# A change to a kernel

A Trainium2 kernel in raw Bass. Each change is traced through the code before it is run; then its result is given, and at the end why.

## The inputs

From the reference program:

~~~python
kernel_name = 'mk_prb_d2_jaxref_r8_b79b87'
~~~

The reference program's inputs, by name, type and shape:

~~~text
L0_attn_x: float32 [2, 2048, 256]
L0_attn_norm1_w: float32 [256]
L0_attn_wq: float32 [256, 128]
L0_attn_wk: float32 [256, 128]
L0_attn_wv: float32 [256, 256]
L0_attn_gk_w1: float32 [256, 16]
L0_attn_gk_w2: float32 [16, 128]
L0_attn_gk_b: float32 [128]
L0_attn_wg: float32 [256, 256]
L0_attn_gnorm_w: float32 [32]
L0_attn_wo: float32 [256, 256]
L0_attn_ffn_norm_w: float32 [256]
L0_attn_w_gate: float32 [256, 704]
L0_attn_w_up: float32 [256, 704]
L0_attn_w_down: float32 [704, 256]
L0_ffn_gate_w: float32 [14, 256]
L0_ffn_cls_w: float32 [14, 256]
L0_ffn_extra_scale: float32 [14]
L0_ffn_extra_bias: float32 [14]
L0_ffn_wg: float32 [14, 176, 256]
L0_ffn_wu: float32 [14, 176, 256]
L0_ffn_wd: float32 [14, 256, 176]
L0_ffn_sg: float32 [352, 256]
L0_ffn_su: float32 [352, 256]
L0_ffn_sd: float32 [256, 352]
L1_attn_norm_w: float32 [256]
L1_attn_in_proj_w: float32 [6448, 256]
L1_attn_conv_w: float32 [3072, 4]
L1_attn_conv_b: float32 [3072]
L1_attn_dt_bias: float32 [48]
L1_attn_A_log: float32 [48]
L1_attn_D_param: float32 [48]
L1_attn_inner_norm_w: float32 [3072]
L1_attn_out_proj_w: float32 [256, 3072]
L1_attn_conv_state: float32 [1, 3072, 3]
L1_attn_ssm_state: float32 [1, 48, 128, 64]
L1_ffn_router_w: float32 [256, 16]
L1_ffn_gate_w: float32 [16, 256, 96]
L1_ffn_up_w: float32 [16, 256, 96]
L1_ffn_down_w: float32 [16, 96, 256]
~~~

## The kernel

This version passes the check below. Parts that the changes do not touch are left out, as marked.

~~~python
from contextlib import ExitStack
import concourse.bass as bass
from concourse import mybir
F32 = mybir.dt.float32
F32R = mybir.dt.float32r
U32 = mybir.dt.uint32
I32 = mybir.dt.int32
ACT = mybir.ActivationFunctionType
ALU = mybir.AluOpType
AX = mybir.AxisListType
P = 128
B, T, D = 2, 2048, 256
KD = D // P
TS = 512
NS = T // TS
NJ = TS // P
# ... lines 17 to 20 left out
E0, NE = 14, 16
IN0, SH0, IN1 = 176, 352, 96
NB, NB1 = 80, 48
HM, PH, NST = 48, 64, 128
# ... lines 25 to 63 left out
    act.activation(out, x, ACT.Ln, bias=eps).then_inc(ph[name + "_ln"], 1)
    need(act, ph, **{name + "_ln": 1})
    act.activation(out, out, ACT.Exp, scale=-0.5).then_inc(ph[name], 1)
def program(nc, xT, table, gla_w, gla_wo, wbc, moe0, ffn0, moe1, mamba, a_dram, outT):
    ctx = ExitStack()
    with ctx:
# ... lines 70 to 73 left out
        bank = ctx.enter_context(nc.psum_tensor("bank", [P, 8, TS], F32))
        tab = sb("tab", [P, TABLE_W])
        def col(name):
            a, b = _cols[name]
            return tab[:, a:b]
# ... lines 79 to 84 left out
        down_drams = (nc.dram_tensor("down0_scratch", (2, IN0 // 2, E0, D), F32, kind="Internal").ap(),
                      nc.dram_tensor("down1_scratch", (IN1, NE, D), F32, kind="Internal").ap())
# ... lines 87 to 98 left out
        ea_drams = tuple(nc.dram_tensor(f"ea_scratch{b}", (HM, T), F32, kind="Internal").ap() for b in range(B))
        dec_dram = nc.dram_tensor("dec_scratch", (B * NS * HM * NJ,), F32, kind="Internal").ap()
        f_dram = nc.dram_tensor("f_scratch", (B * NS, 2, P, KD, TS), F32, kind="Internal").ap()
        ffn_dram = nc.dram_tensor("ffn_split", (ffn0.shape[0] + -(-SH0 // P), P, 2 * MLP_W), F32, kind="Internal").ap()
        acc_dram = nc.dram_tensor("acc_scratch", (B, P, KD, T), F32, kind="Internal").ap()
# ... lines 104 to 113 left out
        st = {n: sb(n, shape) for n, shape in (
            ("b_tok", [P, B * T // P, NST]),
            ("c_feat", [P, B * T]),
            ("cb", [P, B * T // P, P]),
            ("a_tok", [P, B * T // P, HM]),
            ("w_tok", [P, B * T // P, HM]))}
# ... lines 120 to 167 left out
    dve.tensor_scalar(out["expert"], numbers[:, 0], float(E - 1), 0.0, ALU.min, ALU.add).then_inc(p, 1)
# ... lines 169 to 180 left out
    dve.tensor_copy(out["place"], found[:]).then_inc(p, 1)
PLACE_OPS = 30
def layer0(nc, pool, bank, xT, gla_w, gla_wo, ffn0, m_dram, ffn_dram, wi_dram, wo_dram, acc_dram, moe0, moe1, down_drams, rows_dram,
           sorted_dram, disp, swdge, col, colk):
    G = B * NS
# ... lines 186 to 188 left out
    NG = G * NJ
    MLP, RF = MLP_W, 3
    with ExitStack() as own:
        def sb(name, shape, dt=F32):
            return own.enter_context(nc.sbuf_tensor("l0_" + name, shape, dt))
# ... lines 194 to 196 left out
        small = sb("small", [P, 2])
        x = sb("x", [P, KD, TS])
        zeros = sb("zeros", [P, D])
        ph = Phase(nc, pool)
# ... lines 201 to 222 left out
        xc, sq = sb("xc", [P, KD, TS]), sb("sq", [P, KD, TS])
        ln = sb("ln", [P, 2, TS])
        r2 = sb("r2", [P, TS])
        xn = sb("xn", [P, 3, KD, TS])
        base = sb("base", [P, 3, KD, TS])
        h = sb("h", [P, KD, TS])
        h_hi, h_lo = sb("h_hi", [P, KD, TS], F32R), sb("h_lo", [P, KD, TS], F32R)
        rt = router_tiles(sb, "rt0_")
        v = sb("v", [P, 2, NJ, D])
        sgate = sb("sgate", [P, 2, KD, TS])
        g_l, g_m, cum, rest, eb, enb = (sb(n, [P, TS]) for n in ("g_l", "g_m", "cum", "rest", "eb", "enb"))
# ... lines 234 to 239 left out
        one_all, pick_all, comb_all = (sb(n, [P, NG, E0]) for n in ("one_all", "pick_all", "comb_all"))
# ... lines 241 to 245 left out
        x_tok = xo[:].rearrange("p k t -> p (k t)").rearrange("p (j d) -> p j d", d=D)
        og_hi, og_lo = sb("og_hi", [P, KD, TS], F32R), sb("og_lo", [P, KD, TS], F32R)
        y = sb("y", [P, KD, TS])
        f_hi, f_lo = sb("f_hi0", [P, KD, TS], F32R), sb("f_lo0", [P, KD, TS], F32R)
# ... lines 250 to 253 left out
        ph = Phase(nc, pool)
# ... lines 255 to 257 left out
        def done(eng, name, g, per=1):
            if g >= 0:
                eng.wait_ge(ph[name], (g + 1) * per)
        def has(g):
            return 0 <= g < G
        def both(a):
            return a.unsqueeze(1).broadcast_to([P, KD, TS])
# ... lines 265 to 268 left out
        def at(g):
            return g // NS, slice(g % NS * TS, (g % NS + 1) * TS)
# ... lines 271 to 282 left out
        BEATS = range(-1, G + 2)
# ... lines 284 to 526 left out
                def variance(a):
                    done(pe, "sq", a)
                    for k in range(KD):
                        i = pe.matmul(bank[:, 2, :], col("mean"), sq[:, k, :], start=k == 0, stop=k == KD - 1)
                    i.then_inc(ph["var"], 1)
# ... lines 532 to 777 left out
                        pl.tensor_tensor(base[:, a % 3], x[:], xn[:, a % 3], ALU.add).then_inc(ph["base"], 1)
# ... lines 779 to 840 left out
                    dve.tensor_tensor(xn[:, a % 3], xc[:], both(ln[:, 1, :]), ALU.mult).then_inc(ph["xn"], 1)
# ... lines 842 to 854 left out
                    dve.tensor_tensor(f_lo[:], y[:], f_hi[:].bitcast(F32), ALU.subtract).then_inc(ph["f_lo"], 1)
                def wide(t):
                    return t.broadcast_to([P, NJ, E0])
# ... lines 858 to 860 left out
                    dve.scalar_tensor_tensor(rt["one"][:, :, 0:E0], rt["gate"][:], 1.0, lg[:, :, E0:2 * E0],
                                             ALU.add, ALU.mult).then_inc(ph["gated"], 1)
                    done(dve, "gated", a)
                    dve.scalar_tensor_tensor(rt["lg"][:, :, 0:E0], rt["one"][:, :, 0:E0], 0.5, lg[:, :, 0:E0],
                                             ALU.mult, ALU.mult).then_inc(ph["lg"], 1)
# ... lines 866 to 871 left out
                    dve.tensor_tensor(rt["sh"][:, :, 0:E0], rt["bi"][:, :, 0:E0], wide(rt["m"][:, :, 0:1]), ALU.subtract)\
# ... lines 873 to 879 left out
                    dve.tensor_tensor(rt["pr"][:, :, 0:E0], rt["ex"][:, :, 0:E0], wide(rt["m"][:, :, 2:3]), ALU.mult)\
# ... lines 881 to 884 left out
                    dve.tensor_tensor(rt["sh"][:, :, 0:E0], rt["pr"][:, :, 0:E0],
                                      col("scale0").unsqueeze(1).broadcast_to([P, NJ, E0]), ALU.mult).then_inc(ph["scaled"], 1)
# ... lines 887 to 901 left out
                    dve.tensor_tensor(pick, pick, one, ALU.add).then_inc(ph["pick"], 1)
                    done(dve, "pick", a)
                    done(dve, "scaled", a)
                    dve.scalar_tensor_tensor(comb, rt["sh"][:, :, 0:E0], 1.0, pick, ALU.add, ALU.mult).then_inc(ph["comb"], 1)
# ... lines 906 to 982 left out
                    dve.tensor_tensor(base[:, c % 3], bank[:, 0:2, :], base[:, c % 3], ALU.add).then_inc(ph["acc"], 1)
                def centre(a):
                    done(dve, "mean", a)
                    dve.tensor_tensor(xc[:], x[:], both(bank[:, 2, :]), ALU.subtract).then_inc(ph["xc"], 1)
# ... lines 987 to 1061 left out
def experts(nc, pool, bank, moe0, down_dram, sorted_dram, out_dram, disp, swdge, col):
# ... lines 1063 to 1065 left out
    with ExitStack() as own:
# ... lines 1067 to 1114 left out
        with ExitStack() as blocks:
# ... lines 1116 to 1121 left out
            XT, UG, HT, OUT = 0, 2, 4, 6
            ph = Phase(nc, pool)
            def done(eng, name, n):
                if n >= 0:
                    eng.wait_ge(ph[name], n + 1)
            def has(n):
                return 0 <= n < NB
# ... lines 1129 to 1131 left out
            with nc.Block(no_gpsimd_drain=True) as block:
# ... lines 1133 to 1150 left out
                def _(pe):
# ... lines 1152 to 1188 left out
                    for k in BEATS:
# ... lines 1190 to 1193 left out
                        if has(k + 1):
                            _, v = nc.values_load_multi_w_load_instructions(disp["expert"][0:1, k + 1:k + 2],
# ... lines 1196 to 1202 left out
                def _(act):
# ... lines 1204 to 1232 left out
                def _(dve):
# ... lines 1234 to 1257 left out
def front(nc, pool, bank, wbc, acc_dram, rows_out, sorted_dram, f_dram, a_drams, ea_drams, dec_dram, disp, disp1, swdge,
          st, x_all, col, colk):
    G = B * NS
    NG = NS * NJ
    with ExitStack() as own:
        def sb(name, shape, dt=F32):
            return own.enter_context(nc.sbuf_tensor("fr_" + name, shape, dt))
        w_hi, w_lo = sb("bc_hi", [P, KD, D], F32R), sb("bc_lo", [P, KD, D], F32R)
        neg_a, small = sb("neg_a", [HM, 2]), sb("small", [P, 1])
        zeros = sb("zeros", [P, D])
        ph = Phase(nc, pool)
        with nc.sbuf_tensor("fr_bc_raw", [P, KD, D], F32) as w_raw, nc.Block(no_gpsimd_drain=True) as block:
            @block.sync
            def _(sp):
# ... lines 1272 to 1274 left out
            def _(act):
                act.activation(neg_a[:, 0:1], col("A_log")[0:HM], ACT.Exp).then_inc(ph["exp"], 1)
            @block.vector
            def _(dve):
# ... lines 1279 to 1287 left out
        RA = 3
        acc = sb("acc", [P, RA, KD, TS])
        ring = sb("ring", [P, 2, NJ, 2, D])
        z = sb("z", [P, NJ, D])
        xc, sq = sb("xc", [P, KD, TS]), sb("sq", [P, KD, TS])
        ln = sb("ln", [P, 2, TS])
        xn = sb("xn", [P, 2, KD, TS])
        hm = sb("hm", [P, KD, TS])
        f_hi, f_lo = sb("f_hi", [P, KD, TS], F32R), sb("f_lo", [P, KD, TS], F32R)
        b_feat = sb("b_feat", [P, TS])
        q = sb("dt_q", [HM, 12, TS])
        absz, ez, u, lnu, d, corr, ru, mx, dt, adt, a_log, rest = (q[:, i, :] for i in range(12))
        ends = sb("dt_ends", [HM, NJ])
        rt = router_tiles(sb, "rt_")
        one_all, pick_all, comb_all = (sb(n, [P, G * NJ, NE]) for n in ("one_all", "pick_all", "comb_all"))
        count, numbers, found = sb("count", [P, 5, NE]), sb("numbers", [P, 2, NB1]), sb("found", [P, 2, NG])
        ph = Phase(nc, pool)
        def done(eng, name, g, per=1):
            if g >= 0:
                eng.wait_ge(ph[name], (g + 1) * per)
        def has(g):
            return 0 <= g < G
        def at(g):
            return g // NS, slice(g % NS * TS, (g % NS + 1) * TS)
        def both(t):
            return t.unsqueeze(1).broadcast_to([P, KD, TS])
        def groups(g):
            return slice(g * NJ, (g + 1) * NJ)
# ... lines 1316 to 1324 stand in the diff
                def fetch(g):
                    bb, ts = at(g)
                    if g >= RA:
                        sp.wait_ge(ph[f"kept{g % RA}"], g // RA * 16)
                    sp.dma_start(acc[:, g % RA], acc_dram[bb, :, :, ts]).then_inc(ph[f"acc{g % RA}"], 16)
                fetch(0)
                n = sorted_dram.shape[0] // 4
                for i in range(4):
# ... lines 1333 to 1348 stand in the diff
                        sp.dma_start(dec_dram[c * (HM * NJ):(c + 1) * (HM * NJ)].rearrange("(h j) -> h j", h=HM),
                                     ends[:]).then_inc(ph["a_out"], 16)
                done(sp, "f_kept", G - 1, 32)
                done(sp, "a_out", G - 1, 48)
                for r in range(RA):
                    sp.wait_ge(ph[f"kept{r}"], ((G - 1 - r) // RA + 1) * 16)
# ... lines 1355 to 1361 stand in the diff
                            i = pe.transpose(bank[:, k, j * P:(j + 1) * P], z[:, j, k * P:(k + 1) * P], col("ident"))
                    i.then_inc(ph["turned"], 1)
                def steps(c):
                    done(pe, "hm", c, KD)
                    done(pe, "mx", c - 1)
                    done(pe, "absz", c - 1)
                    for k in range(KD):
                        i = pe.matmul(bank[0:HM, 6, :], colk("wdt")[:, k, :], hm[:, k, :], start=k == 0, stop=k == KD - 1)
                    i.then_inc(ph["dt_ps"], 1)
                def logits(c):
# ... lines 1372 to 1377 left out
                    i.then_inc(ph["logits"], 1)
                def mean(a):
# ... lines 1380 to 1383 left out
                    i.then_inc(ph["mean"], 1)
                def variance(a):
                    done(pe, "sq", a)
                    for k in range(KD):
                        i = pe.matmul(bank[:, 2, :], col("mean"), sq[:, k, :], start=k == 0, stop=k == KD - 1)
                    i.then_inc(ph["var"], 1)
                def project(c):
                    done(pe, "f_lo", c)
                    done(pe, "cb", c - 1)
                    done(pe, "c_feat", c - 1)
                    for m in range(2):
                        for k in range(KD):
                            cs = slice(m * P, m * P + P)
                            i = mm3(pe, bank[:, 4 + m, :], (w_hi[:, k, cs], w_lo[:, k, cs]),
# ... lines 1398 to 1404 stand in the diff
                            i = pe.transpose(bank[:, j // 2, o:o + P], xn[:, c % 2, k, j * P:(j + 1) * P], col("ident"))
                    i.then_inc(ph["xt"], 1)
# ... lines 1407 to 1414 stand in the diff
                def scores(c):
                    done(pe, "c_feat", c)
                    for j in range(NJ):
                        o = c * TS + j * P
                        i = pe.matmul(bank[:, 4, j * P:(j + 1) * P], b_feat[:, j * P:(j + 1) * P],
                                      st["c_feat"][:, o:o + P], start=True, stop=True)
                    i.then_inc(ph["cb_ps"], 1)
                def tokens(c):
                    done(pe, "wend", c)
                    done(pe, "lg", min(c + 1, G - 1))
                    for m, src in ((0, a_log), (1, rest)):
                        for j in range(NJ):
                            o = 64 + (m * NJ + j) * HM
                            i = pe.transpose(bank[:, 3, o:o + HM], src[:, j * P:(j + 1) * P], col("ident")[0:HM, 0:HM])
                    i.then_inc(ph["at_ps"], 1)
                def ranks(bb):
                    done(pe, "comb", (bb + 1) * NS - 1)
                    done(pe, "b_tok", (bb + 1) * NS - 1)
                    n = NG * NE
                    pick = pick_all[:, bb * NG:(bb + 1) * NG, :].rearrange("p g e -> p (g e)")
# ... lines 1435 to 1441 stand in the diff
                        steps(c)
                        logits(c)
                    if has(a):
                        rows_turned(a)
                    if has(c - 1):
                        tokens(c - 1)
                    if has(c):
                        project(c)
                    if has(a):
# ... lines 1451 to 1470 stand in the diff
                            n = a * NJ + j
                            act.wait_ge(swdge[f"in{a % 2}{j}"], (a // 2 + 1) * 32)
                            act.activation(z[:, j], ring[:, a % 2, j, 0, :], ACT.Copy, scale=disp["weight"][:, 0, n:n + 1])\
# ... lines 1474 to 1483 stand in the diff
                        done(act, "at_ps", c - 1)
                        for m, n in ((0, "a_tok"), (1, "w_tok")):
# ... lines 1486 to 1513 stand in the diff
                        done(act, "bt_ps", c)
                        act.activation(st["b_tok"][:, groups(c), :].rearrange("p j n -> p (j n)"), bank[:, 7, :], ACT.Copy)\
                            .then_inc(ph["b_tok"], 1)
# ... lines 1517 to 1523 stand in the diff
            def _(pl):
                def gather(g):
                    done(pl, "z", g - 2, NJ)
                    for j in range(NJ):
                        n = g * NJ + j
                        if j >= 2:
                            pl.wait_ge(swdge[f"in{g % 2}{j - 2}"], (g // 2 + 1) * 32)
                        for c in range(2):
                            pl.indirect_dma_start(ring[:, g % 2, j, c, :], None, rows_out[:],
                                                  bass.IndirectOffsetOnAxis(ap=disp["place"][:, c, n:n + 1], axis=0))\
# ... lines 1534 to 1546 stand in the diff
                        done(pl, "x_tok", NS - 1)
                        for n in range(*SCATTER[k]):
                            for i in range(2):
                                m = 2 * n + i
                                if m >= 4:
                                    pl.wait_ge(swdge[f"sent0{m % 4}"], m // 4 * 16)
                                pl.indirect_dma_start(sorted_dram[:], bass.IndirectOffsetOnAxis(ap=disp1["place"][:, i, n:n + 1], axis=0),
                                                      x_all[:, n, :], None).then_inc(swdge[f"sent0{m % 4}"], 16)
# ... lines 1555 to 1561 stand in the diff
                            done(dve, "first", n)
# ... lines 1563 to 1656 stand in the diff
                    bb = routed(k + 1)
                    if bb is not None:
                        done(dve, "ranks", bb)
                        js = slice(bb * NG, (bb + 1) * NG)
                        spare = ring[:].rearrange("p a j c d -> p (a j c d)") if bb else \
# ... lines 1662 to 1669 left out
def experts1(nc, pool, bank, moe1, down_dram, sorted_dram, rows_out, acc_dram, disp1, swdge, x_all, col):
    G = B * NS
    NI = moe1.shape[0]
    GU, HH, Q = 2 * IN1, IN1, 8
    N = B * NB1
    NG = NS * NJ
    with ExitStack() as own:
# ... lines 1677 to 1681 left out
        with ExitStack() as setup:
# ... lines 1683 to 1691 left out
            def place(i):
# ... lines 1693 to 1695 left out
            with nc.Block(no_gpsimd_drain=True) as block:
                @block.sync
                def _(sp):
                    sp.wait_ge(swdge["ordered1"], NI * 16)
                    for h in range(2):
                        sp.dma_start(wd_raw[:, half(h)], down_dram[:, half(h)]).then_inc(ph[f"down{h}"], 16)
                        for i in range(h * RG // 2, (h + 1) * RG // 2):
                            sp.dma_start(place(i), moe1[i, :, 0:2 * KD * P]).then_inc(ph[f"raw{i}"], 16)
                    for i in range(RG, NI):
                        if (i - RG) % 4 == 0:
                            sp.wait_ge(ph["down_low"], (i - RG) // 4 + 1)
                        sp.dma_start(place(i), moe1[i, :, 0:2 * KD * P]).then_inc(ph[f"raw{i}"], 16)
                @block.scalar
                def _(act):
                    for i in range(NI):
                        if i in (0, RG // 2):
                            h = i // (RG // 2)
                            act.wait_ge(ph[f"down{h}"], 16)
                            act.activation(wd_hi[:, half(h)], wd_raw[:, half(h)], ACT.Copy).then_inc(ph["down_high"], 1)
                        act.wait_ge(ph[f"raw{i}"], 16)
                        for k in range(KD):
                            act.activation(columns(gu_hi, i, k), tile_of(i, k), ACT.Copy).then_inc(ph["high"], 1)
                @block.vector
                def _(dve):
# ... lines 1720 to 1735 left out
        acc = sb("acc", [P, 2, KD, TS])
        ring = x_all[:, 0:4 * NJ, :].rearrange("p (a j c) d -> p a j c d", a=2, c=2)
        z = x_all[:, 4 * NJ:5 * NJ, :]
        IN, UG, HT, OUT, SUM = 0, 2, 4, 5, 6
        ph = Phase(nc, pool)
        def done(eng, name, n, per=1):
            if n >= 0:
                eng.wait_ge(ph[name], (n + 1) * per)
        def has(n):
            return 0 <= n < N
        def rows(n):
            return slice(n * P, (n + 1) * P)
        def at(g):
            return g // NS, slice(g % NS * TS, (g % NS + 1) * TS)
        FIRST, EVERY = NB1 + 12, 8
        BEATS = range(-2, N + 3)
        def sent(eng, b):
            for r in range(4):
                eng.wait_ge(swdge[f"sent{b}{r}"], NG // 2 * 16)
# ... lines 1755 to 1757 left out
        with nc.Block(no_gpsimd_drain=True) as block:
            @block.sync
            def _(sp):
                def fetch(g):
                    bb, ts = at(g)
                    if g >= 2:
                        sp.wait_ge(ph[f"kept{g % 2}"], g // 2 * 16)
                    sp.dma_start(acc[:, g % 2], acc_dram[bb, :, :, ts]).then_inc(ph[f"acc{g % 2}"], 16)
                def keep(g):
                    bb, ts = at(g)
                    done(sp, "sum", g)
                    sp.dma_start(acc_dram[bb, :, :, ts], acc[:, g % 2]).then_inc(ph[f"kept{g % 2}"], 16)
# ... lines 1770 to 1789 left out
                    if g + 2 < G:
                        fetch(g + 2)
                for r in range(2):
# ... lines 1793 to 1799 stand in the diff
                    for k in range(KD):
                        i = pe.transpose(bank[:, IN + n % 2, k * P:(k + 1) * P], x[:, n % RX, k * P:(k + 1) * P], col("ident"))
                    i.then_inc(ph["xt"], 1)
# ... lines 1803 to 1828 left out
                def rows_turned(g):
# ... lines 1830 to 1834 left out
                    i.then_inc(ph["turned"], 1)
                for k in BEATS:
                    if has(k + 2):
# ... lines 1838 to 1847 stand in the diff
                        down(k - 2)
                    if slice_of(k - 1) is not None:
                        rows_turned(slice_of(k - 1))
# ... lines 1851 to 1853 left out
            def _(act):
# ... lines 1855 to 1859 left out
                def tanh(n):
                    done(act, "gu", n)
                    done(act, "gated", n - 2)
                    act.activation(th[:, n % 2], bank[:, UG + n % 2, 0:HH], ACT.Tanh, scale=0.5).then_inc(ph["th"], 1)
                def hidden_high(n):
                    done(act, "ht", n)
                    done(act, "out", n - 2)
                    act.activation(h_hi[:, n % 2], bank[0:HH, HT, 0:P], ACT.Copy, scale=0.5).then_inc(ph["h_hi"], 1)
                def out(n):
# ... lines 1869 to 1871 left out
                    act.activation(y[:, n % RO], bank[:, OUT, 0:D], ACT.Copy).then_inc(ph["y"], 1)
# ... lines 1873 to 1893 left out
            def _(pl):
# ... lines 1895 to 1918 left out
            def _(dve):
                def low(n):
                    done(dve, "x_hi", n)
                    dve.tensor_tensor(x_lo[:, n % 2].rearrange("p k t -> p (k t)"), bank[:, IN + n % 2, 0:D],
                                      x_hi[:, n % 2].rearrange("p k t -> p (k t)").bitcast(F32), ALU.subtract).then_inc(ph["x_lo"], 1)
# ... lines 1924 to 1960 left out
    t = {n: sb(tag + n, [P, NJ, NE]) for n in ("lg", "sh", "ex", "pr", "bi", "pick", "one")}
# ... lines 1962 to 1967 left out
def ssm(nc, pool, bank, m_dram, wi_dram, wo_dram, a_drams, ea_drams, dec_dram, acc_dram, f_dram, outT, st, vec_dram, swdge, col):
    with ExitStack() as own:
        def sb(name, shape, dt=F32):
            return own.enter_context(nc.sbuf_tensor(name, shape, dt))
        b_tok, c_feat, cb, a_tok, w_tok = (st[n] for n in ("b_tok", "c_feat", "cb", "a_tok", "w_tok"))
        G = B * NS
        N, R, HALF = G * NCT, 3, NCT // 2
# ... lines 1975 to 1977 left out
        ea = sb("ea", [P, R, TS])
# ... lines 1979 to 1988 left out
        x_tok, xd = sb("x_tok", [P, NJ, P]), sb("xd", [P, NJ, P])
# ... lines 1990 to 1995 left out
        acc = sb("acc", [P, KD, TS])
        X, Z, XT, INTRA, INTER, UPD, OUT = 1, 0, 2, 3, 4, 5, 6
        ph = Phase(nc, pool)
        def done(eng, name, g, per=1):
            if g >= 0:
                eng.wait_ge(ph[name], (g + 1) * per)
        def landed(eng, name, g, per=16):
            eng.wait_ge(ph[f"{name}{g % R}"], (g // R + 1) * per)
        def has(g):
            return 0 <= g < N
# ... lines 2006 to 2011 left out
        BEATS = range(N + 6)
# ... lines 2013 to 2082 left out
                def project(g, dst, m, name):
                    s = g // NCT
                    if g % NCT == 0:
                        pe.wait_ge(ph[f"f{s % 2}"], (s // 2 + 1) * 32)
                    for k in range(KD):
                        a = (2 * k + m) * P
                        i = mm3(pe, bank[:, dst, :], (wi[:, g % R, a:a + P], wi[:, g % R, MP_IN + a:MP_IN + a + P]),
                                (f[:, s % 2, 0, k, :], f[:, s % 2, 1, k, :]), k == 0, k == KD - 1)
                    i.then_inc(ph[name], 1)
# ... lines 2092 to 2100 left out
                def update(g):
                    done(pe, "xd", g)
                    done(pe, "state", g - 1, NJ)
                    for j in range(NJ):
                        i = pe.matmul(bank[:, UPD, chunk(j)], b_tok[:, g // NCT * NJ + j, :], xd[:, j, :],
                                      start=True, stop=True)
                    i.then_inc(ph["u"], 1)
# ... lines 2108 to 2355 left out
                    dve.tensor_tensor(o, o, yr[:].unsqueeze(1).broadcast_to([P, KD, TS]), ALU.mult).then_inc(ph["scaled"], 1)
# ... lines 2357 to 2386 left out
        a0, _ = _cols[name]
# ... lines 2388 to 2433 left out
    for routed, shared, down in (("wg", "sg", False), ("wu", "su", False), ("wd", "sd", True)):
# ... lines 2435 to 2460 left out
~~~

## The check

Each version is built for the chip and then run in the instruction-level simulator with its race detector on. The run must end, and the outputs must be finite and agree with the reference within bounds. A version can fail by a data race, a semaphore race, a deadlock, NaN or inf, wrong values, a read of memory that it has not written, or a refusal by the build. The simulator fills memory that was never written with NaN and refuses most reads of bytes that still belong to an earlier tile. The race detector takes semaphore waits and drains, with what follows from them, as order. Queue order serves between TensorE's matmuls and transposes, except in the row-tile case below; on another engine it does not order a compute instruction's write after an earlier compute instruction's read, whatever the distance. It also counts as data races, when nothing orders them, two engines on one PSUM bank and 32-partition quadrant, reads included; two matmuls from different row tiles of one tiling mode into one bank and quadrant; and two Pool instructions in which different Q7 cores both read or both write the same 16 partitions, the cores being counted from each operand's start partition. A wait on an engine's compute instruction covers its earlier compute instructions. Most reads of SBUF or PSUM bytes last written under another tensor's name are refused, padding included.

## Change 1, to the kernel above

~~~diff
--- before.py
+++ after.py
@@ -1316,9 +1316,9 @@
         def wide(t):
             return t.broadcast_to([P, NJ, NE])
         def routed(k):
-            return (k - 1) // NS - 1 if k > 1 and (k - 1) % NS == 0 else None
-        BEATS = range(G + 2)
-        SCATTER = {NS + 2: (0, 5), NS + 3: (5, 10), NS + 4: (10, NG)}
+            return (k - 2) // NS - 1 if k > 2 and (k - 2) % NS == 0 else None
+        BEATS = range(G + 3)
+        SCATTER = {NS + 3: (0, 5), NS + 4: (5, 10), NS + 5: (10, NG)}
         with nc.Block(no_gpsimd_drain=True) as block:
             @block.sync
             def _(sp):
@@ -1333,16 +1333,18 @@
                     sp.dma_start(sorted_dram[i * n:(i + 1) * n].rearrange("(p r) d -> p r d", p=P),
                                  zeros[:].unsqueeze(1).broadcast_to([P, n // P, D])).then_inc(ph["cleared"], 16)
                 for k in BEATS:
-                    a, c = k, k - 1
+                    a, b, c = k, k - 1, k - 2
                     if has(a + 1):
                         fetch(a + 1)
+                    if has(b):
+                        bb, ts = at(b)
+                        done(sp, "base", b)
+                        sp.dma_start(acc_dram[bb, :, :, ts], acc[:, b % RA]).then_inc(ph[f"kept{b % RA}"], 16)
+                        done(sp, "f_lo", b)
+                        sp.dma_start(f_dram[b, 0], f_hi[:].bitcast(F32)).then_inc(ph["f_kept"], 16)
+                        sp.dma_start(f_dram[b, 1], f_lo[:].bitcast(F32)).then_inc(ph["f_kept"], 16)
                     if has(c):
                         bb, ts = at(c)
-                        done(sp, "base", c)
-                        sp.dma_start(acc_dram[bb, :, :, ts], acc[:, c % RA]).then_inc(ph[f"kept{c % RA}"], 16)
-                        done(sp, "f_lo", c)
-                        sp.dma_start(f_dram[c, 0], f_hi[:].bitcast(F32)).then_inc(ph["f_kept"], 16)
-                        sp.dma_start(f_dram[c, 1], f_lo[:].bitcast(F32)).then_inc(ph["f_kept"], 16)
                         done(sp, "ea", c)
                         sp.dma_start(a_drams[bb][:, ts], a_log).then_inc(ph["a_out"], 16)
                         sp.dma_start(ea_drams[bb][:, ts], absz).then_inc(ph["a_out"], 16)
@@ -1355,7 +1357,7 @@
             @block.tensor
             def _(pe):
                 def rows_turned(a):
-                    done(pe, "x_tok", a - 2)
+                    done(pe, "x_tok", a - 3)
                     for j in range(NJ):
                         done(pe, "z", a * NJ + j)
                         for k in range(KD):
@@ -1398,7 +1400,7 @@
                                     (f_hi[:, k, :], f_lo[:, k, :]), k == 0, k == KD - 1)
                     i.then_inc(ph["bc_ps"], 1)
                 def token_rows(c):
-                    done(pe, "acc_sum", min(c + 1, G - 1))
+                    done(pe, "acc_sum", min(c + 2, G - 1))
                     for j in range(NJ):
                         for k in range(KD):
                             o = (j % 2) * D + k * P
@@ -1407,8 +1409,8 @@
                 def turn(c):
                     done(pe, "b_feat", c)
                     done(pe, "b_tok", c - 1)
-                    if routed(c + 1) is not None:
-                        done(pe, "place", routed(c + 1), PLACE_OPS)
+                    if routed(c + 2) is not None:
+                        done(pe, "place", routed(c + 2), PLACE_OPS)
                     for j in range(NJ):
                         i = pe.transpose(bank[:, 7, j * P:(j + 1) * P], b_feat[:, j * P:(j + 1) * P], col("ident"))
                     i.then_inc(ph["bt_ps"], 1)
@@ -1435,7 +1437,7 @@
                     pe.matmul(bank[:, 7, 0:n], col("causal128"), pick, start=True, stop=True)
                     pe.matmul(bank[:, 7, n:2 * n], col("mean"), pick, start=True, stop=True).then_inc(ph["ranks"], 1)
                 for k in BEATS:
-                    a, c = k, k - 1
+                    a, c = k, k - 2
                     if routed(k) is not None:
                         ranks(routed(k))
                     if has(c):
@@ -1451,20 +1453,14 @@
                         mean(a)
                     if has(c):
                         token_rows(c)
-                    if has(a):
-                        variance(a)
-                    if has(c):
                         turn(c)
                         scores(c)
+                    if has(a):
+                        variance(a)
             @block.scalar
             def _(act):
                 for k in BEATS:
-                    a, c = k, k - 1
-                    if has(c):
-                        done(act, "hm", c, KD)
-                        done(act, "bc_ps", c - 1)
-                        done(act, "f_kept", c - 1, 32)
-                        act.activation(f_hi[:], hm[:], ACT.Copy).then_inc(ph["f_hi"], 1)
+                    a, b, c = k, k - 1, k - 2
                     if has(a):
                         done(act, "turned", a - 1)
                         for j in range(NJ):
@@ -1474,10 +1470,27 @@
                                 .then_inc(ph["first"], 1)
                     if has(c):
                         done(act, "dt_ps", c)
-                        done(act, "a_out", c - 1, 48)
                         act.activation(absz, bank[0:HM, 6, :], ACT.Abs, bias=col("dt_bias")[0:HM]).then_inc(ph["absz"], 1)
                         done(act, "absz", c)
                         act.activation(ez, absz, ACT.Exp, scale=-1.0).then_inc(ph["ez"], 1)
+                    if has(b):
+                        done(act, "var", b)
+                        done(act, "hm", b - 1, KD)
+                        done(act, "xn", b - 1)
+                        act.activation(ln[:, 0, :], bank[:, 2, :], ACT.Ln, bias=small[:], scale=1.0 + 1e-5).then_inc(ph["rr_ln"], 1)
+                        act.activation(ln[:, 1, :], bank[:, 2, :], ACT.Ln, bias=col("eps5")).then_inc(ph["ln_out"], 1)
+                    if has(c):
+                        done(act, "u", c)
+                        act.activation(lnu, u, ACT.Ln).then_inc(ph["lnu"], 1)
+                    if has(b):
+                        done(act, "ln_out", b)
+                        act.activation(ln[:, 1, :], ln[:, 1, :], ACT.Exp, scale=-0.5).then_inc(ph["rstd"], 1)
+                        done(act, "rr_ln", b)
+                        act.activation(ln[:, 0, :], ln[:, 0, :], ACT.Exp, scale=-0.5).then_inc(ph["rr"], 1)
+                    if has(c):
+                        done(act, "lnu", c)
+                        done(act, "a_out", c - 1, 48)
+                        act.activation(ru, lnu, ACT.Exp, scale=-1.0).then_inc(ph["ru"], 1)
                         done(act, "shifted", c)
                         act.activation(rt["ex"][:], rt["sh"][:], ACT.Exp).then_inc(ph["rexp"], 1)
                     if has(c - 1):
@@ -1486,28 +1499,20 @@
                             i = act.activation(st[n][:, groups(c - 1), :].rearrange("p j h -> p (j h)"),
                                                bank[:, 3, 64 + m * NJ * HM:64 + (m + 1) * NJ * HM], ACT.Copy)
                         i.then_inc(ph["tok"], 1)
+                    if has(c):
+                        done(act, "bc_ps", c)
+                        act.activation(b_feat[:], bank[:, 4, :], ACT.Copy).then_inc(ph["b_feat"], 1)
+                        act.activation(st["c_feat"][:, c * TS:(c + 1) * TS], bank[:, 5, :], ACT.Copy).then_inc(ph["c_feat"], 1)
+                    if has(b):
+                        done(act, "hm", b, KD)
+                        done(act, "bc_ps", b - 1)
+                        done(act, "f_kept", b - 1, 32)
+                        act.activation(f_hi[:], hm[:], ACT.Copy).then_inc(ph["f_hi"], 1)
                     if has(a):
                         done(act, "xc", a)
                         done(act, "var", a - 1)
                         act.activation(sq[:], xc[:], ACT.Square).then_inc(ph["sq"], 1)
                     if has(c):
-                        done(act, "bc_ps", c)
-                        act.activation(b_feat[:], bank[:, 4, :], ACT.Copy).then_inc(ph["b_feat"], 1)
-                        act.activation(st["c_feat"][:, c * TS:(c + 1) * TS], bank[:, 5, :], ACT.Copy).then_inc(ph["c_feat"], 1)
-                        done(act, "u", c)
-                        act.activation(lnu, u, ACT.Ln).then_inc(ph["lnu"], 1)
-                    if has(a):
-                        done(act, "var", a)
-                        done(act, "hm", a - 1, KD)
-                        act.activation(ln[:, 0, :], bank[:, 2, :], ACT.Ln, bias=small[:], scale=1.0 + 1e-5).then_inc(ph["rr_ln"], 1)
-                        act.activation(ln[:, 1, :], bank[:, 2, :], ACT.Ln, bias=col("eps5")).then_inc(ph["ln_out"], 1)
-                        done(act, "ln_out", a)
-                        act.activation(ln[:, 1, :], ln[:, 1, :], ACT.Exp, scale=-0.5).then_inc(ph["rstd"], 1)
-                        done(act, "rr_ln", a)
-                        act.activation(ln[:, 0, :], ln[:, 0, :], ACT.Exp, scale=-0.5).then_inc(ph["rr"], 1)
-                    if has(c):
-                        done(act, "lnu", c)
-                        act.activation(ru, lnu, ACT.Exp, scale=-1.0).then_inc(ph["ru"], 1)
                         done(act, "xt", c)
                         act.activation(x_all[:, groups(c), :].rearrange("p (q j) d -> p q (j d)", q=2), bank[:, 0:2, :], ACT.Copy)\
                             .then_inc(ph["x_tok"], 1)
@@ -1517,7 +1522,7 @@
                         done(act, "a", c)
                         act.activation(ends[:], a_log[:, P - 1::P], ACT.Exp).then_inc(ph["ends"], 1)
                         done(act, "ends", c)
-                        act.activation(absz, a_log, ACT.Exp).then_inc(ph["ea"], 1)
+                        act.activation(ru, a_log, ACT.Exp).then_inc(ph["ea"], 1)
                         done(act, "rest", c)
                         act.activation(rest, rest, ACT.Exp).then_inc(ph["wend"], 1)
             @block.gpsimd
@@ -1534,13 +1539,13 @@
                                 .then_inc(swdge[f"in{g % 2}{j}"], 16)
                 gather(0)
                 for k in BEATS:
-                    a, c = k, k - 1
-                    if has(c):
-                        done(pl, "xn", c)
-                        done(pl, "xc", c)
-                        pl.tensor_tensor(acc[:, c % RA], acc[:, c % RA], xn[:, c % 2], ALU.add).then_inc(ph["base"], 1)
+                    a, b = k, k - 1
                     if has(a + 1):
                         gather(a + 1)
+                    if has(b):
+                        done(pl, "xn", b)
+                        done(pl, "xc", b)
+                        pl.tensor_tensor(acc[:, b % RA], acc[:, b % RA], xn[:, b % 2], ALU.add).then_inc(ph["base"], 1)
                     if k in SCATTER:
                         done(pl, "place", 0, PLACE_OPS)
                         done(pl, "cleared", 3, 16)
@@ -1555,7 +1560,7 @@
             @block.vector
             def _(dve):
                 for k in BEATS:
-                    a, c = k, k - 1
+                    a, b, c = k, k - 1, k - 2
                     if has(a):
                         for j in range(NJ):
                             n = a * NJ + j
@@ -1563,94 +1568,97 @@
                             dve.scalar_tensor_tensor(z[:, j], ring[:, a % 2, j, 1, :], disp["weight"][:, 1, n:n + 1], z[:, j],
                                                      ALU.mult, ALU.add).then_inc(ph["z"], 1)
                     if has(c):
-                        done(dve, "logits", c)
-                        dve.tensor_copy(rt["lg"][:], bank[:, 3, 0:NJ * NE].rearrange("p (j e) -> p j e", j=NJ)).then_inc(ph["lg"], 1)
-                        done(dve, "f_hi", c)
-                        dve.tensor_tensor(f_lo[:], hm[:], f_hi[:].bitcast(F32), ALU.subtract).then_inc(ph["f_lo"], 1)
-                        done(dve, "lg", c)
-                        dve.tensor_reduce(rt["m"][:, :, 0:1], rt["lg"][:], AX.X, ALU.max).then_inc(ph["rmax"], 1)
-                        done(dve, "rmax", c)
-                        dve.tensor_tensor(rt["sh"][:], rt["lg"][:], wide(rt["m"][:, :, 0:1]), ALU.subtract).then_inc(ph["shifted"], 1)
-                    if has(a):
-                        dve.wait_ge(ph[f"acc{a % RA}"], (a // RA + 1) * 16)
-                        done(dve, "turned", a)
-                        dve.tensor_tensor(acc[:, a % RA], bank[:, 0:KD, :], acc[:, a % RA], ALU.add).then_inc(ph["acc_sum"], 1)
-                    if has(c):
                         done(dve, "dt_ps", c)
                         done(dve, "absz", c)
                         dve.tensor_scalar(mx, bank[0:HM, 6, :], col("dt_bias")[0:HM], 0.0, ALU.add, ALU.max).then_inc(ph["mx"], 1)
                         done(dve, "ez", c)
                         dve.tensor_scalar_add(u, ez, 1.0).then_inc(ph["u"], 1)
-                    if has(a):
-                        done(dve, "mean", a)
-                        dve.tensor_tensor(xc[:], acc[:, a % RA], both(bank[:, 2, :]), ALU.subtract).then_inc(ph["xc"], 1)
-                    if has(c):
+                        done(dve, "logits", c)
+                        dve.tensor_copy(rt["lg"][:], bank[:, 3, 0:NJ * NE].rearrange("p (j e) -> p j e", j=NJ)).then_inc(ph["lg"], 1)
                         done(dve, "u", c)
                         dve.tensor_scalar_add(d, u, -1.0).then_inc(ph["d"], 1)
+                        done(dve, "lg", c)
+                        dve.tensor_reduce(rt["m"][:, :, 0:1], rt["lg"][:], AX.X, ALU.max).then_inc(ph["rmax"], 1)
+                        done(dve, "d", c)
+                        dve.tensor_tensor(corr, ez, d, ALU.subtract).then_inc(ph["c"], 1)
+                        done(dve, "rmax", c)
+                        dve.tensor_tensor(rt["sh"][:], rt["lg"][:], wide(rt["m"][:, :, 0:1]), ALU.subtract).then_inc(ph["shifted"], 1)
+                    if has(a):
+                        dve.wait_ge(ph[f"acc{a % RA}"], (a // RA + 1) * 16)
+                        done(dve, "turned", a)
+                        dve.tensor_tensor(acc[:, a % RA], bank[:, 0:KD, :], acc[:, a % RA], ALU.add).then_inc(ph["acc_sum"], 1)
+                    if has(b):
+                        done(dve, "rstd", b)
+                        done(dve, "base", b - 2)
+                        done(dve, "xt", b - 2)
+                        dve.tensor_tensor(xn[:, b % 2], xc[:], both(ln[:, 1, :]), ALU.mult).then_inc(ph["xn"], 1)
+                        done(dve, "rr", b)
+                        done(dve, "f_hi", b - 1)
+                        done(dve, "dt_ps", b - 1)
+                        for i in range(KD):
+                            dve.scalar_tensor_tensor(hm[:, i, :], xc[:, i, :], col("norm_m")[:, i:i + 1], ln[:, 0, :],
+                                                     ALU.mult, ALU.mult).then_inc(ph["hm"], 1)
+                    if has(a):
+                        done(dve, "mean", a)
+                        done(dve, "xn", a - 1)
+                        done(dve, "hm", a - 1, KD)
+                        dve.tensor_tensor(xc[:], acc[:, a % RA], both(bank[:, 2, :]), ALU.subtract).then_inc(ph["xc"], 1)
+                    if has(c):
+                        done(dve, "c", c)
+                        done(dve, "ru", c)
+                        dve.tensor_tensor(d, corr, ru, ALU.mult).then_inc(ph["cr"], 1)
                         done(dve, "rexp", c)
                         dve.tensor_reduce(rt["m"][:, :, 1:2], rt["ex"][:], AX.X, ALU.add).then_inc(ph["rsum"], 1)
-                        done(dve, "d", c)
-                        dve.tensor_tensor(corr, ez, d, ALU.subtract).then_inc(ph["c"], 1)
+                        done(dve, "cr", c)
+                        done(dve, "lnu", c)
+                        dve.tensor_tensor(dt, lnu, d, ALU.add).then_inc(ph["sp"], 1)
                         done(dve, "rsum", c)
                         dve.reciprocal(rt["m"][:, :, 2:3], rt["m"][:, :, 1:2]).then_inc(ph["rrec"], 1)
+                        done(dve, "sp", c)
+                        done(dve, "mx", c)
+                        dve.tensor_tensor(dt, dt, mx, ALU.add).then_inc(ph["dt"], 1)
                         done(dve, "rrec", c)
                         dve.tensor_tensor(rt["pr"][:], rt["ex"][:], wide(rt["m"][:, :, 2:3]), ALU.mult).then_inc(ph["prob"], 1)
+                        done(dve, "dt", c)
+                        dve.tensor_scalar_mul(adt, dt, neg_a[:, 1:2]).then_inc(ph["adt"], 1)
                         done(dve, "prob", c)
                         for j in range(NJ):
                             dve.max(rt["top"][:, j, :], rt["pr"][:, j, :]).then_inc(ph["top"], 1)
+                        done(dve, "adt", c)
+                        done(dve, "at_ps", c - 1)
+                        done(dve, "a_out", c - 1, 48)
+                        dve.tensor_tensor_scan(a_log, col("scan128")[0:HM], adt, 0.0, ALU.mult, ALU.add).then_inc(ph["a"], 1)
                         done(dve, "top", c, NJ)
                         for j in range(NJ):
                             dve.max_index(rt["idx"][:, j, :], rt["top"][:, j, :], rt["pr"][:, j, :]).then_inc(ph["idx"], 1)
+                        done(dve, "a", c)
+                        a3 = a_log.rearrange("p (j t) -> p j t", j=NJ)
+                        dve.tensor_tensor(rest.rearrange("p (j t) -> p j t", j=NJ),
+                                          a3[:, :, P - 1:P].broadcast_to([HM, NJ, P]), a3, ALU.subtract).then_inc(ph["rest"], 1)
+                    if has(b):
+                        done(dve, "f_hi", b)
+                        done(dve, "bc_ps", b - 1)
+                        dve.tensor_tensor(f_lo[:], hm[:], f_hi[:].bitcast(F32), ALU.subtract).then_inc(ph["f_lo"], 1)
+                    if has(c):
+                        js = groups(c)
+                        one, pick, comb = one_all[:, js, :], pick_all[:, js, :], comb_all[:, js, :]
                         dve.tensor_tensor(rt["m"][:, :, 3:4], rt["top"][:, :, 0:1], rt["top"][:, :, 1:2], ALU.add)\
                             .then_inc(ph["topsum"], 1)
                         done(dve, "idx", c, NJ)
                         dve.tensor_copy(rt["idf"][:], rt["idx"][:]).then_inc(ph["idf"], 1)
                         done(dve, "topsum", c)
                         dve.reciprocal(rt["m"][:, :, 0:1], rt["m"][:, :, 3:4]).then_inc(ph["toprec"], 1)
-                    if has(a):
-                        done(dve, "rstd", a)
-                        done(dve, "base", a - 2)
-                        done(dve, "xt", a - 2)
-                        dve.tensor_tensor(xn[:, a % 2], xc[:], both(ln[:, 1, :]), ALU.mult).then_inc(ph["xn"], 1)
-                        done(dve, "rr", a)
-                        done(dve, "f_hi", a - 1)
-                        done(dve, "dt_ps", a - 1)
-                        for i in range(KD):
-                            dve.scalar_tensor_tensor(hm[:, i, :], xc[:, i, :], col("norm_m")[:, i:i + 1], ln[:, 0, :],
-                                                     ALU.mult, ALU.mult).then_inc(ph["hm"], 1)
-                    if has(c):
-                        js = groups(c)
-                        one, pick, comb = one_all[:, js, :], pick_all[:, js, :], comb_all[:, js, :]
-                        done(dve, "c", c)
-                        done(dve, "ru", c)
-                        dve.tensor_tensor(d, corr, ru, ALU.mult).then_inc(ph["cr"], 1)
                         done(dve, "idf", c)
                         io = col("iota")[:, 0:NE].unsqueeze(1).broadcast_to([P, NJ, NE])
                         dve.tensor_tensor(one, io, wide(rt["idf"][:, :, 0:1]), ALU.is_equal).then_inc(ph["hot"], 1)
-                        done(dve, "cr", c)
-                        done(dve, "lnu", c)
-                        dve.tensor_tensor(dt, lnu, d, ALU.add).then_inc(ph["sp"], 1)
                         dve.tensor_tensor(pick, io, wide(rt["idf"][:, :, 1:2]), ALU.is_equal).then_inc(ph["hot"], 1)
-                        done(dve, "sp", c)
-                        done(dve, "mx", c)
-                        dve.tensor_tensor(dt, dt, mx, ALU.add).then_inc(ph["dt"], 1)
+                        done(dve, "toprec", c)
+                        dve.tensor_tensor(rt["sh"][:], rt["pr"][:], wide(rt["m"][:, :, 0:1]), ALU.mult).then_inc(ph["scaled"], 1)
                         done(dve, "hot", c, 2)
                         dve.tensor_tensor(pick, pick, one, ALU.add).then_inc(ph["pick"], 1)
-                        done(dve, "dt", c)
-                        dve.tensor_scalar_mul(adt, dt, neg_a[:, 1:2]).then_inc(ph["adt"], 1)
-                        done(dve, "toprec", c)
-                        dve.tensor_tensor(rt["sh"][:], rt["pr"][:], wide(rt["m"][:, :, 0:1]), ALU.mult).then_inc(ph["scaled"], 1)
-                        done(dve, "adt", c)
-                        done(dve, "at_ps", c - 1)
-                        done(dve, "a_out", c - 1, 48)
-                        dve.tensor_tensor_scan(a_log, col("scan128")[0:HM], adt, 0.0, ALU.mult, ALU.add).then_inc(ph["a"], 1)
                         done(dve, "scaled", c)
                         done(dve, "pick", c)
                         dve.tensor_tensor(comb, rt["sh"][:], pick, ALU.mult).then_inc(ph["comb"], 1)
-                        done(dve, "a", c)
-                        a3 = a_log.rearrange("p (j t) -> p j t", j=NJ)
-                        dve.tensor_tensor(rest.rearrange("p (j t) -> p j t", j=NJ),
-                                          a3[:, :, P - 1:P].broadcast_to([HM, NJ, P]), a3, ALU.subtract).then_inc(ph["rest"], 1)
                         done(dve, "cb_ps", c)
                         dve.tensor_tensor(st["cb"][:, js, :], bank[:, 4, :].rearrange("p (j t) -> p j t", j=NJ),
                                           col("causal128").unsqueeze(1).broadcast_to([P, NJ, P]), ALU.mult).then_inc(ph["cb"], 1)
@@ -1793,7 +1801,7 @@
                     sp.wait_ge(ph[f"kept{r}"], G // 2 * 16)
             @block.tensor
             def _(pe):
-                expert = {}
+                expert, EL = {}, 4
                 def turn(n):
                     pe.wait_ge(ph[f"x{n % RX}"], (n // RX + 1) * 16)
                     done(pe, "x_lo", n - 2)
@@ -1838,10 +1846,11 @@
                         turn(k + 2)
                     if has(k):
                         gate_up(k)
-                    if has(k + 1):
-                        _, v = nc.values_load_multi_w_load_instructions(disp1["expert"][0:1, k + 1:k + 2],
+                    if has(k + 1) and (k + 1) % EL == 0:
+                        n = min(EL, N - k - 1)
+                        _, v = nc.values_load_multi_w_load_instructions(disp1["expert"][0:1, k + 1:k + 1 + n],
                                                                        engines=(mybir.EngineType.PE,), min_val=0, max_val=NE - 1)
-                        expert[k + 1] = v[0]
+                        expert.update({k + 1 + i: v[i] for i in range(n)})
                     if has(k - 1):
                         turn_hidden(k - 1)
                     if has(k - 2):
~~~

### Trace

1. The hunks in diff order.
 - `routed`, `BEATS`, `SCATTER`: moved one beat later for a three-stage pipeline, 11 beats.
 - SP: the `base`/`f_lo` stores move to `b = k - 1`; the `a_out` stores stay under `c`, now `k - 2`.
 - PE: `rows_turned` waits `x_tok` a-3; `token_rows` waits `acc_sum` c+2; `turn` uses `routed(c + 2)`; `variance(a)` goes last.
 - ACT: reordered over a, b, c. The `a_out` wait moves from before `absz` to before `ru`, and exp(a_log) goes to `ru`, no longer to `absz`.
 - Pool: `gather` goes before `base`, which is now for b.
 - DVE: reordered, with `xn`, `hm`, `f_lo` for b, and new waits before `xc`, `hm` and `f_lo`.
 - experts1: expert registers are loaded four at a time (`EL = 4`).

2. Beats and routing. G = 8, NS = 4. `routed(6)` = 0 and `routed(10)` = 1; the last beat is 10. Slice 3 is c at beat 5 and slice 7 at beat 9, so `comb` and `b_tok` have been issued before `ranks` at 6 and 10. DVE asks `routed(k + 1)` at beats 5 and 9, after its `comb` of slices 3 and 7. At beat 6 `turn(4)` tests `routed(6)` and waits for `place`. SCATTER starts at beat 7, when `x_tok` 3 is in the past. The numbering is consistent. The alternative `spare` buffer for bb = 0 is left out, so its lifetime cannot be judged.

3. Do PSUM banks 0 and 1 stay ordered? At beat 3 `rows_turned(3)` waits `x_tok` 0, the last ACT read of `token_rows(0)`. Before that, a = 1 and a = 2 wait for `z`, which DVE issues after `acc_sum(a-1)`; a wait on an engine's compute instruction covers its earlier compute instructions. `token_rows(0)` at beat 2 waits `acc_sum` 2. At c = 6 and 7 the `min` gives 7. Both directions close.

4. Bank 2: ACT now reads var(b) in the beat in which PE issues `mean(a)`. DVE's `acc_sum(a)` comes before `xn(b)`, so that wait no longer carries the order. The waits in `mean` are in left-out lines, so this point stays open.

5. `acc`, three slots. `fetch(3)` at beat 2 waits `kept0` ≥ 16, and the store of slice 0 is issued at beat 1. `fetch(7)` at beat 6 waits `kept1` ≥ 32, covering slices 1 and 4. `base(b)` waits `xn` b and `xc` b, after the mean read. Closed.

6. Single-buffered `hm`, `f_hi`, `f_lo`, `xc`. ACT writes `f_hi` for b after `bc_ps` b-1, `f_kept` b-1 and `hm` b. DVE writes `hm(b)` after `f_hi` b-1, `dt_ps` b-1 and, through `rr` b, which ACT issues after waiting for `u` b-1, `f_lo` b-1. `xc(a)` waits `xn` a-1 and `hm` a-1. `f_lo(b)` waits `bc_ps` b-1, while its `f_kept` b-1 order comes through `f_hi` b. `xn(b)` waits `base` and `xt` of b-2. These reuses are covered.

7. Can the queues stall? At a middle beat, k = 4: a = 4, b = 3, c = 2. PE `steps(2)` needs `hm` 2 from beat 3. ACT `absz(2)` and `ez(2)` follow, then DVE `u(2)`. ACT `ln(3)` needs `var` 3 from beat 3. `rstd(3)` needs DVE only as far as `u(2)`. `xn(3)` and `hm(3)` follow, then `xc(4)` once `mean(4)` has run. `variance(4)` waits for `sq(4)`, which ACT issues after `f_hi(3)`, and that needs only `hm(3)` and past stores. No cycle appears in the printed lines. At beats 0 and 1 the negative indices skip their waits; at 8 to 10 a is absent and then b.

8. Who reads what the `ea` instruction writes? ACT now runs
 `act.activation(ru, a_log, ACT.Exp).then_inc(ph["ea"], 1)`.
 SP, on an unchanged context line, still runs
 `sp.dma_start(ea_drams[bb][:, ts], absz).then_inc(ph["a_out"], 16)`
 after `done(sp, "ea", c)`. `absz` is `q[:, 0, :]` and `ru` is `q[:, 6, :]`, two distinct rows. The store therefore carries |dt + bias| where exp(a_log) is expected. The values are finite but wrong.

9. Is the next write to `absz` ordered after that store? The wait `done(act, "a_out", c - 1, 48)` that stood before `absz` has been moved below it, before `ru`. Take c = 0 and c = 1. At beat 2 SP issues the DMA reading `absz` once `ea` ≥ 1. At beat 3 ACT waits `dt_ps` ≥ 2 and writes `absz`. ACT has waited by then, among others, for `dt_ps` 2, which PE posts after `hm` 1, `mx` 0 and `absz` 0; for `turned` 2; and for `f_kept` of slice 0 from beat 2. None of its waits by then is on `a_out`. The `a_out` ≥ 48 waits of ACT (`ru(1)`) and of DVE (`a(1)`) both stand after this write in their chains.

10. Could another DMA's semaphore cover it? `f_kept` counts the `f_dram` stores, and `kept` the `acc` store. The Trainium skill's page on DMA says completion is not FIFO per issuing engine, and that the ordering available is that DMA's own completion semaphore. So nothing orders the DMA read of `absz` for slice 0 before ACT's write of `absz` for slice 1, and the pair recurs at every later slice. The write-after-read is open.

11. The new `ru` use: `ru(c)` is read by DVE's `cr`, and exp(a_log) overwrites it after `a` c, which comes after `cr` through the `sp`, `dt`, `adt` chain. Closed. `a_log(c)` and `ends(c)` keep their own `a_out` waits on DVE and, for `ends`, through `a` c.

12. experts1: N = 96, EL = 4. At k = -1 entries 0 to 3 are loaded, at k = 3 entries 4 to 7, and the last load is 92 to 95. Each is issued before `gate_up` of the first of them. Indices close; register capacity in the builder cannot be read from these lines.

13. Weighing: the half-made switch from `absz` to `ru` gives both an unordered DMA read against an ACT write in `front`, on every schedule, and wrong values in `ea_drams`, which only an output comparison at the end would reveal. The race detector meets the first one earlier. The forecast is a data race on `absz`, at slice 1's write against slice 0's store.

Verdict before the run: it fails with a data race (chance of passing: 3 in 100).

### Result

The version failed with a data race.

~~~text
RaceCondition: Single-core race (core 0)
READ(fr_dt_q) without proper synchronization with prior op WRITE(fr_dt_q) which is Activation instruction #818, but this READ is only synchronized with Activation instructions through #812. The current op is SDMA packets on HWDGE queue of SP (qSPDynamicHW) engines 0,1,2,3,4,5,6,7,8,9,10,11,12,13,14,15 (#539 on engine 0).
Prior Instruction I-16295 : ACT Activation wait:S[sig20]>=2 out=[dt.float32@fr_dt_q_set:[[6144, 48], [1, 512]]] in=[dt.float32@bank_set+3072:[[4096, 48], [1, 512]], dt.float32@tab_set+2046:[[2392, 48], [1, 1]], 1, 0] func=ActivationFunctionType.Abs  update:S[sig30]++1
Current Instruction I-15491 :  SP DMACopy out=[dt.float32@ea_scratch0_set:[[2048, 48], [1, 512]]] in=[dt.float32@fr_dt_q_set:[[6144, 48], [1, 512]]] queue=qSPDynamicHW mode=Copy oob_is_err=True cce_op=AluOpType.bypass single_packet=False ant_dge_precooked=True  update:S[sig10]+=16
~~~

## Trying a fix

Steps 8 and 9 found it. Activation #818, waiting for sig20 >= 2, is the Abs of slice 1 writing `absz`; SP's DMA into `ea_scratch0` (#539 on engine 0) is slice 0's store, ordered only through #812. The store must read `ru`, the row that `ea` now writes.

~~~diff
--- before.py
+++ after.py
@@ -1348,5 +1348,5 @@
                         done(sp, "ea", c)
                         sp.dma_start(a_drams[bb][:, ts], a_log).then_inc(ph["a_out"], 16)
-                        sp.dma_start(ea_drams[bb][:, ts], absz).then_inc(ph["a_out"], 16)
+                        sp.dma_start(ea_drams[bb][:, ts], ru).then_inc(ph["a_out"], 16)
                         sp.dma_start(dec_dram[c * (HM * NJ):(c + 1) * (HM * NJ)].rearrange("(h j) -> h j", h=HM),
                                      ends[:]).then_inc(ph["a_out"], 16)
~~~

The store waits for `ea` c, which now covers the row it reads, and the next write of `ru` waits for `a_out` 48 of the slice before. `absz` is then read only by ACT's `ez`, and before its next write of `absz` ACT waits for `u` c, which DVE issues after waiting for `ez` c, so its early rewrite is safe. Counts and space are unchanged. The remaining risks are the left-out waits in `mean` for bank 2 and the left-out `spare` buffer; the odds still favour a pass. Chance of passing: 86 in 100.

The patched version passed the check.

The run confirms that SP's store belongs on `ru`; it does not prove the wait in `mean`, the `spare` lifetime or the `EL = 4` loads one by one, and the patched version was not run on a chip. The patch cures the fault, adds no wait and gives up no overlap or part of the change. Writing exp back to `absz` behind the old `a_out` wait would also serve, but would give up part of the change.

## Why change 1 failed

The deciding rule is that a buffer which a DMA reads may be rewritten only when something orders the write after those reads. The Trainium skill's DMA page names the wait for it, on the full count of that DMA's completion semaphore. Within one ring a later packet's write also comes after an earlier packet's read, which step 10 leaves out, but before its write ACT had waited for no DMA issued after this store. Before the change, the `a_out` wait before `absz` protected this store. A chip would be harmed: the pair is unordered there too, and the code shows that `ea_drams` gets |dt + bias| instead of exp(a_log) on any schedule.

The trace in hindsight. Steps 8 to 10 decided it, and they hold.

Step 7 is false where it says `f_hi(3)` "needs only `hm(3)` and past stores". At beat 4 it also waits for `bc_ps` of slice 2, from that beat's `project(2)`, and ACT first passes `shifted(2)` and `at_ps(1)`. Step 1 is false where it lists new waits before `hm`: `rr`, `f_hi` and `dt_ps` stood there before the change, and on DVE only `xc` and `f_lo` gained waits.

The wrong values of step 8 were never run to a comparison, because the race ended the run first. The patched version stores `ru` and lacks that fault. Step 4 rested on left-out lines in `mean`, step 2 on the left-out `spare` buffer and step 12 on unseen register capacity. The failing run does not settle the first two; it had passed the build, which settles the register capacity. The patched version keeps all three as they were and passed the check.

To carry over. When a change moves a result to another buffer and moves the reuse wait with it, check that every DMA reading the old buffer moved too. Otherwise, the DMA carries other data, and the next write to the old buffer is unordered against it unless something else orders that write after its reads.
